# A change to a kernel

A Trainium2 kernel in raw Bass. Each change is traced through the code before it is run; then its result is given, and at the end why.

## The inputs

From the reference program:

~~~python
kernel_name = 'mk_decoder_preln_d2_seqx_r4_ca5b38'
~~~

The reference program's inputs, by name, type and shape:

~~~text
x: float32 [8, 112, 512]
ctx_2048: float32 [8, 375, 512]
mask_Bx1xSxS_fk0: float32 [8, 1, 112, 112]
mask_BxS2_bk0: bool [8, 375]
L0_attn_Wq: float32 [512, 32, 64]
L0_attn_bq: float32 [32, 64]
L0_attn_Wk: float32 [512, 8, 64]
L0_attn_bk: float32 [8, 64]
L0_attn_Wv: float32 [512, 8, 64]
L0_attn_bv: float32 [8, 64]
L0_attn_Wo: float32 [32, 64, 512]
L0_attn_bo: float32 [512]
L0_attn_sinks: float32 [32]
L0_xattn_Wq: float32 [512, 512]
L0_xattn_Wk: float32 [512, 512]
L0_xattn_Wv: float32 [512, 512]
L0_xattn_Wo: float32 [512, 512]
L0_xattn_gate: float32 [1, 32, 1, 1]
L0_ffn_router_logits: float32 [512, 8]
L0_ffn_gating_einsum: float32 [8, 2, 512, 512]
L0_ffn_linear: float32 [8, 512, 512]
L0_ffn_per_expert_scale: float32 [8]
L0_ffn_router_scale: float32 [512]
L1_attn_Wq: float32 [2048, 512]
L1_attn_Wk_down: float32 [64, 512]
L1_attn_Wk_up: float32 [512, 64]
L1_attn_Wv_down: float32 [96, 512]
L1_attn_Wv_up: float32 [512, 96]
L1_attn_k_anchor: float32 [512]
L1_attn_v_anchor: float32 [512]
L1_attn_Wo: float32 [512, 2048]
L1_ffn_amp_w: float32 [512, 512]
L1_ffn_amp_b: float32 [512]
L1_ffn_ph_w: float32 [512, 512]
L1_ffn_ph_b: float32 [512]
L1_ffn_ent_w: float32 [2, 512, 2048]
L1_ffn_ent_b: float32 [2, 2048]
L1_ffn_ent_pw: float32 [2, 2048, 512]
L1_ffn_ent_pb: float32 [2, 512]
L1_ffn_path_w: float32 [2, 2, 512, 512]
L1_ffn_path_b: float32 [2, 2, 512]
L1_ffn_phase: float32 [2, 2, 512]
L1_ffn_ln3_g: float32 [2, 512]
L1_ffn_ln3_b: float32 [2, 512]
L1_ffn_ln4_g: float32 [2, 512]
L1_ffn_ln4_b: float32 [2, 512]
~~~

## The kernel

This version passes the check below. Parts that the changes do not touch are left out, as marked.

~~~python
from contextlib import ExitStack
import numpy as np
import concourse.bass as bass
from concourse import mybir
F32 = mybir.dt.float32
U8 = mybir.dt.uint8
U32 = mybir.dt.uint32
ALU = mybir.AluOpType
ACT = mybir.ActivationFunctionType
AX = mybir.AxisListType
NBATCH = 8
S = 112
D = 512
SC = 375
KC = 125
UB = 2
NU = NBATCH // UB
UT = UB * S
FMIN = float(np.finfo(np.float32).min)
NT = NBATCH * S // 128
# ... lines 21 to 23 left out
class Sems:
# ... lines 25 to 32 left out
    def up(self, name, key, by=1):
        self.n[name] = self.n.get(name, 0) + by
        assert (name, key) not in self.value, (name, key)
        self.value[name, key] = self.n[name]
        return self.of(name), by
    def landed(self, name, key):
        return self.up(name, key, 16)
    def at(self, name, key):
        return (self.of(name), 0) if self.counting else (self.of(name), self.counted[name, key])
    def again(self):
        self.counted, self.value, self.n, self.counting = self.value, {}, {}, False
class Waits:
    def __init__(self, e):
        self.e, self.seen = e, {}
    def wait_ge(self, sem, value):
        if value > self.seen.get(sem.name, 0):
            self.seen[sem.name] = value
            self.e.wait_ge(sem, value)
# ... lines 51 to 53 left out
    def wait_ge(self, *a, **k):
        return self
    indirect_dma_start = matmul = transpose = activation = tensor_tensor = tensor_scalar = scalar_tensor_tensor = wait_ge
    tensor_reduce = tensor_copy = bn_stats = bn_aggr = reciprocal = memset = dma_start = wait_ge
def spread(main, fill, cost):
    out, spent, k = [], 0.0, 0
    every = sum(cost(s) for s in main) / max(1e-9, sum(cost(s) for s in fill)) if fill else 0.0
    due = 0.0
    for s in main:
        out.append(s)
        spent += cost(s)
        while k < len(fill) and due + cost(fill[k]) * every / 2 <= spent:
            out.append(fill[k])
            due += cost(fill[k]) * every
            k += 1
    return out + fill[k:]
CST = {}
def constants():
    parts = []
    def add(name, a):
        at = sum(p.shape[1] for p in parts)
# ... lines 75 to 116 left out
    add("first", np.tile(SLOTS * np.arange(8), (128, 1)))
# ... lines 118 to 130 left out
COST = {"turn": 0.45, "kq0": 1.6, "vp0": 1.75, "s0": 1.3, "p0": 0.42, "v0": 0.8, "w0": 6.9,
        "pj": 1.55, "rt": 0.4, "vx": 1.75, "ck": 2.55, "cv": 3.5, "xs": 0.45, "xc": 0.65, "xt": 0.42, "xct": 0.45,
# ... lines 133 to 135 left out
def cost(step):
    return COST.get(step[0], 0.0)
def rows(st, bs):
    return [("stats", st, b) for b in bs] + [("scale", st, b) for b in bs] + [("turn", st, b) for b in bs]
def norms(st, bs):
    return [("stats", st, b) for b in bs] + [("scale", st, b) for b in bs]
def turns(st, bs):
    return [("turn", st, b) for b in bs]
def expert_rows(bs):
    out = [("scale", 2, bs[0])]
    for b in bs[1:]:
        out += [("scale", 2, b), ("turn", 2, b - 1)]
    return out + [("turn", 2, bs[-1])]
def project0(u):
    return [("kq0", u, c) for c in range(2)] + [("vp0", u, i) for i in range(UB)] + [("kq0", u, c) for c in range(2, 10)]
def attend0(n):
    at = [(m // 4, m % 4) if 0 <= m < 4 * NU else None for m in (n, n - 1, n - 2)]
    here, behind, last = at
# ... lines 154 to 163 left out
    if last:
        out.append(("w0", *last))
# ... lines 166 to 168 left out
def projectx(u):
    out, behind = [], None
    for c in range(4):
        for which in range(2):
            out.append(("pj", u, c, which))
            if behind:
                out.append(("rt", *behind))
            behind = (u, c, which)
    return out + [("rt", *behind)]
def context(b):
    return [("ck", b, c) for c in range(4)] + [("cv", b, t) for t in range(3)]
TASKS = [(b, c, kind) for b in range(NBATCH) for c in range(4) for kind in ("own", 0, 1)]
GAP = {"own": 3.0, 0: 6.5, 1: 5.0}
def shifts(n):
    if n >= len(TASKS):
        return []
    b, c, kind = TASKS[n]
    return [("xm", b, c, k) for k in range(3)] if kind == "own" else [("cm", b, c, kind, r) for r in (0, 2)]
def attendx():
    gaps = []
    for n in range(len(TASKS) + 3):
        turns, tail, mine = [], [], shifts(n)
        if 2 <= n < len(TASKS) + 2:
            b, c, kind = TASKS[n - 2]
            turns = [("xt", b, c, par) for par in range(2)] if kind == "own" else [("xct", b, c, kind, t) for t in range(3)]
        head = []
        for k in range(3):
            head += mine[k:k + 1] + turns[k:k + 1]
        if n < len(TASKS):
            b, c, kind = TASKS[n]
            if kind == 0:
                head.append(("xe", b, c))
            head += [("ce", b, c, kind, r) for r in (0, 2)] if kind != "own" else []
        if 2 <= n < len(TASKS) + 2 and TASKS[n - 2][2] == "own":
            tail.append(("xm", *TASKS[n - 2][:2], 3))
        if n >= 3:
            b, c, kind = TASKS[n - 3]
            tail += [("xv", b, c, par) for par in range(2)] if kind == "own" else [("xcv", b, c, kind, t) for t in range(3)]
            if kind == 1:
                tail.append(("xu", b, c))
        gaps.append((head, tail))
    for b in range(NBATCH):
        for k, step in ((2, ("xd", b)), (3, ("xr", b)), (4, ("xb", b)), (5, ("xw", b))):
            head, tail = gaps[min(12 * (b + 1) + k, len(gaps) - 1)]
            if step[0] in ("xd", "xr") or 12 * (b + 1) + k >= len(gaps):
                tail.append(step)
            else:
                head.append(step)
            if step[0] == "xw":
                tail.append(("stats", 2, b))
    return gaps
# ... lines 220 to 254 stand in the diff
        for s in head + tail:
            out += [s] + at_end.get(s, [])
    return out
def experts():
    out = [("load", "front", 3), ("load", "we", 0), ("load", "w1s", 0), ("scale", 2, 7), ("turn", 2, 7), ("route",)] + part([3]) + [("rank",)]
    out += part(range(4, FRONT)) + [("ea", 0, k) for k in range(FRONT)] + [("put", b) for b in range(NBATCH)]
    out += [("load", "experts", 0), ("load", "rows", 0), ("load", "we", 1), ("load", "rows", 1), ("load", "rows", 2), ("load", "we", 2)]
    out += [("bt", 0), ("pc", 0), ("pc", 2)]
    for j in range(NBLK + 1):
        if j < NBLK:
            out += [("gu", j), ("load", "gu", j + 3)]
        if j == NBLK - 1:
            out += [("load", "back", 1), ("load", "w1q", 0)]
        if j + 1 < NBLK:
            out += [("bt", j + 1), ("load", "rows", j + 3)]
        if j:
            out += [("dn", j - 1), ("load", "dn", j + 2), ("load", "y", j - 1)]
        if j == NBLK - 2:
            out += [("load", "back", 0), ("load", "w1q", 3)]
        if j == NBLK - 1:
            out += [("ea", 0, k) for k in range(FRONT, 16)]
    return out + part(range(FRONT, 16)) + [("get", 0), ("get", 1)]
def project1(u):
    return [("td", u, 0), ("td", u, 1), ("ku", u, 0), ("ku", u, 1)] + [("vp1", u, i) for i in range(UB)] + [
        ("kq1", u, c) for c in range(8)]
def attend1(n):
    at = [(m // 4, m % 4) if 0 <= m < 4 * NU else None for m in (n, n - 1, n - 2)]
    here, behind, last = at
    out = []
    if here:
        out += [("s1", *here), ("c1", *here, 0)]
    if behind:
        out += [("p1", *behind, r) for r in range(2)]
    if here:
        out.append(("c1", *here, 1))
    if last:
        out.append(("w1", *last))
    if behind:
        out += [("v1", *behind, r) for r in range(2)]
    if here:
        out.append(("d1", *here))
    return out
def pace1(step):
    return float(step[0] == "d1") if step[0] in ("p1", "s1", "c1", "v1", "d1", "w1") else cost(step)
def readout():
    out, waves = [], (2, 3, 6, 7)
    for b in range(NBATCH + 3):
        if b + 1 < NBATCH:
            out += [("turn", 4, b + 1)]
        if b == 0:
            out += norms(4, (2,))
        if 1 <= b <= NBATCH:
            out.append(("t5", b - 1))
        if b < NBATCH:
            out += [("r5", b)]
            if b + 2 < NBATCH:
                out += [("load", "c5t", b + 2)]
            if 0 < b < NBATCH - 2:
                out += norms(4, (b + 2,))
# ... lines 314 to 317 left out
        if 1 <= b <= NBATCH:
            out.append(("v5", b - 1))
            if b + 1 < NBATCH:
                out += [("load", "c5", b + 1)]
        if b in waves:
            out += [("sine", waves.index(b))]
        if b >= 3:
            out += [("turn", 5, b - 3)] if b - 3 < NBATCH - 1 else []
        if 2 <= b < NBATCH + 2:
            out += norms(5, (b - 2,))
    return out + [("turn", 5, NBATCH - 1)]
def products():
    out = []
    for k in range(16):
        out += part([k], 1) + [("wc", 1, m) for m in (0, 2)] * (k == 15)
# ... lines 333 to 335 left out
        if k % 4 == 3:
            out.append(("load", "rest", (1, 2, 0, 3)[k // 4]))
    return out
def pace0(step):
    if step[0] in ("p0", "s0", "v0", "m0", "w0", "d0"):
        return 2.0 - step[-1] if step[0] == "d0" else 0.0
    return cost(step)
def build_order():
    out = [("load", "x", 0), ("load", "cst", 0), ("load", "w0k", 0), ("load", "w0q", 0), ("load", "w0v", 0), ("load", "row", 0)]
    out += [("load", "x", 1)] + [("load", "w0q", n) for n in range(1, 4)] + [("load", "x", 2), ("load", "x", 3), ("load", "w0o", 0)]
    out.append(("load", "fill", 0))
    kq, begin = [("kq0", 0, c) for c in range(10)], attend0(0)
    out += rows(0, (0, 1)) + kq[:4] + [("vp0", 0, 0), ("first", 0), ("bo", 0), ("vp0", 0, 1), ("bo", 1)] + kq[4:6]
    out += begin[:3] + norms(0, (2, 3)) + kq[6:8] + begin[3:4] + kq[8:9] + turns(0, (2, 3)) + kq[9:] + begin[4:]
    out += [("bo", 2), ("bo", 3)]
    for u in range(NU - 1):
        nxt = project0(u + 1)
        if u + 2 < NU:
            bs = (2 * u + 4, 2 * u + 5)
            if u == 0:
                out += nxt[:4]
                nxt = nxt[4:]
            nxt = norms(0, bs) + nxt[:4] + turns(0, bs) + nxt[4:]
        else:
            nxt = norms(1, (0, 1)) + nxt[:4] + turns(1, (0, 1)) + norms(1, (2, 3)) + nxt[4:] + turns(1, (2, 3))
        out += spread([s for n in range(u == 0, 4) for s in attend0(4 * u + n)], nxt, pace0)
    out += [("load", "wx", n) for n in range(4)] + [("load", "ct", 0)]
    out += attend0(4 * NU - 4)
    out += spread([s for n in range(4 * NU - 3, 4 * NU + 2) for s in attend0(n)],
                  projectx(0) + [("zeros", 0), ("vx", 0)] + [("ck", 0, c) for c in range(4)], pace0)
    out += [("load", "mask", 0), ("load", "vanch", 0)] + [("cv", 0, t) for t in range(3)] + [("load", "ct", 1)]
    out += cross() + [("scale", 2, 6), ("turn", 2, 6)]
    out += experts()
    out += [("load", "w1q", 1), ("mix", 0), ("stats", 3, 0), ("mix", 1), ("stats", 3, 1), ("scale", 3, 0), ("scale", 3, 1), ("get", 2), ("get", 3)]
    out += [("load", "w1q", 2), ("wc", 0, 0), ("wc", 0, 2), ("get", 4), ("get", 5)] + turns(3, (0, 1)) + project1(0)[:6]
    kq = project1(0)[6:]
    out += kq[:1] + [("mix", 2), ("get", 6)] + kq[1:2] + [("mix", 3), ("get", 7)] + norms(3, (2, 3)) + kq[2:3] + [("mix", 4)]
    out += kq[3:4] + [("mix", 5)] + kq[4:5] + turns(3, (2, 3)) + [("mix", 6)]
    begin = attend1(0)
    out += [("mix", 7)] + begin[:-1] + kq[5:7] + begin[-1:] + kq[7:] + [("load", "w1o", n) for n in (2, 3, 0, 1)] + [("load", "mu", 0)]
    for u in range(NU):
        nxt = project1(u + 1) if u + 1 < NU else []
        if u + 2 < NU:
            bs = (2 * u + 4, 2 * u + 5)
            nxt = norms(3, bs) + nxt[:6] + turns(3, bs) + nxt[6:]
        if u == NU - 1:
            out += [("load", "c5t", 0), ("load", "ent", 1, 1), ("load", "c5t", 1), ("load", "ent", 1, 2)]
            nxt = norms(4, (0, 1)) + turns(4, (0,))
        out += spread([s for n in range(u == 0, 4) for s in attend1(4 * u + n)], nxt, pace1)
    out += [("load", "c5", 0), ("load", "c5", 1), ("mu",)]
    out += attend1(4 * NU) + attend1(4 * NU + 1)
    out += [("load", "ent", 1, 0), ("load", "ent", 1, 3), ("load", "rows2a", 0)]
    steps, fill = products(), readout()
    n, m = steps.index(("ent", 1, 14, 0)), fill.index(("v5", NBATCH - 1)) + 1
    out += spread(steps[:n], fill[:m], cost)
    n2 = steps.index(("ent", 1, 15, 0))
    out += fill[m:-4] + steps[n:n2] + fill[-4:-1] + steps[n2:] + fill[-1:]
    out += [("load", "rows2b", 0)]
# ... lines 394 to 401 left out
    steps = [(l, part, t) for l in range(2) for part in range(2) for t in range(NT)]
    last = len(steps) - 1
    out.append(("turnh", 0, *steps[0]))
    for n, s in enumerate(steps):
        if n + 4 < NT:
            out.append(("wave", n + 4))
        if n == NT:
            out += [("load", "xf", t) for t in range(NT)]
        if 2 * NT <= n < 3 * NT:
            out.append(("xf", n - 2 * NT))
        if n + 1 < len(steps):
            out.append(("turnh", n + 1, *steps[n + 1]))
        out.append(("prod", n, *s))
        if n:
            out.append(("fin", n - 1, *steps[n - 1]))
    out.append(("fin", last, *steps[last]))
    return out + [("load", "out", t) for t in range(NT)]
# ... lines 419 to 421 left out
def psum_use(step, late):
    k, a = step[0], step[1:]
    if k == "turn":
        at = {0: ALL if a[1] < 2 else ANY, 1: ANY if a[1] < 2 else LOW, 2: LOW, 3: ANY, 4: (5, 6, 7),
              5: (4 + a[1] % 2,)}[a[0]]
        return at, 1, [("xT", a)]
    if k in ("kq0", "kq1", "ku"):
        return ALL if k == "kq0" and a[0] == 0 and a[1] < 6 else ANY, 1, [("rope_in", (k, *a))]
# ... lines 430 to 444 left out
    anyx = LOW if late else ANY
    if k == "pj":
        return anyx, 1, [("pj", a)]
    if k == "rt":
        return anyx, 1, [("rsin", a)]
    if k == "vx":
        return anyx, 1, [("vx", a)]
    if k in ("ck", "cv"):
        return anyx, 1, [(("even_out", "odd_out")[a[1] % 2], step)]
    if k == "xs":
        return (0, 1, 2, 3), 4, [("masked", a)] * 4
    if k == "xc":
# ... lines 457 to 499 left out
def place(order):
    bank, past = {}, {}
    taken, frees = [-1] * 8, [None] * 8
    late = False
    for n, step in enumerate(order):
        late = late or step == ("load", "mask", 0)
        group = step[0] == "ent" and step[2] not in chunk_starts(step[1])
        may, count, events = psum_use(step, late)
        if not count:
            continue
        got = list(may) if len(may) == count else sorted(may, key=lambda m: (taken[m], m))[:count]
# ... lines 511 to 516 left out
RSIZE = 18784
LQS, LOS = [1, 2, 6, 8], [0, 3, 4, 9]
GROUPS = [(3, 7, 8), (0, 1, 2), (4, 6, 9)]
def program(nc, a, out):
    with ExitStack() as ctx:
# ... lines 522 to 524 left out
        up, at, landed = sems.up, sems.at, sems.landed
# ... lines 526 to 528 left out
        x = sb("x", [128, NBATCH, D])
        xT = sb("xT", [128, 4, NBATCH * S])
        W = sb("W", [128, WSLOTS, 2048])
        R = sb("R", [128, RSIZE])
# ... lines 533 to 535 left out
        st = sb("st", [128, NBATCH, 6])
        mv = sb("mv", [128, NBATCH, 2])
        rstd = sb("rstd", [128, NBATCH])
        veps = sb("veps", [128, NBATCH])
# ... lines 540 to 572 left out
        def two(t):
            return t.rearrange("p (b n) -> p b n", b=UB)
# ... lines 575 to 579 left out
        for z in range(2):
            Q.append(carve(16 * UT).rearrange("p (c a n) -> p c a n", c=8, a=2))
            K.append(carve(4 * UT).rearrange("p (c a n) -> p c a n", c=2, a=2))
            V.append(carve(UB * 512).rearrange("p (b h n) -> p b h n", b=UB, h=8))
# ... lines 584 to 587 left out
        PT = [carve(448) for _ in range(3)] + [row[:, 1096:1544]]
# ... lines 589 to 605 left out
        MK = carve(NBATCH * S).rearrange("p (b n) -> p b n", b=NBATCH)
        SX = carve(2 * 896).rearrange("p (z n) -> p z n", z=2)
        P = [by4(carve(1500)) for _ in range(3)]
        PX = [carve(448) for _ in range(3)] + [X1[:, 7644:8092], row[:, 0:448], row[:, 448:896]]
        Vc = [X1[:, 3072 * z:3072 * z + 3072].rearrange("p (t n) -> p t n", t=3) for z in range(2)]
        KcT.append(by4(X1[:, 6144:7644]))
        ctx_task = [t for t in TASKS if t[2] != "own"]
# ... lines 613 to 620 left out
        XN2 = carve(NBATCH * D).rearrange("p (b n) -> p b n", b=NBATCH)
# ... lines 622 to 628 left out
        rt = R[:, RSIZE - 9 * D - 24 * 64:RSIZE - 9 * D].rearrange("p (z n) -> p z n", z=24)
# ... lines 630 to 632 left out
        slot_no, expert_no = rt[:, 12, 0:16].bitcast(U32), rt[:, 12, 16:16 + MORE].bitcast(U32)
        def gate_up(g, k, lo):
            return W[:, GROUPS[g][k // 2], (k % 2) * 1024 + lo:(k % 2) * 1024 + lo + 128]
        xs_rows = nc.dram_tensor("xs_rows", (NBLK * SLOTS, D), F32, kind="Internal").ap()
        ys_rows = nc.dram_tensor("ys_rows", (NBLK * SLOTS, D), F32, kind="Internal").ap()
# ... lines 638 to 640 left out
        LV = carve(2 * UB * 512).rearrange("p (z b n) -> p z b n", z=2, b=UB)
# ... lines 642 to 685 left out
        def parts_of(t):
            out, f = [], 128 * t
            while f < 128 * t + 128:
# ... lines 689 to 692 left out
        def rsl(r, n):
            return rt[0:S, n, :].rearrange("p (b n) -> p b n", b=8)
# ... lines 695 to 697 left out
        for n, step in enumerate([s for s in order if s[0] == "scale" and s[1] != 2]):
            key = step[1:]
            slot_of[key], slot_past[key] = n % 2, last_of[n % 2]
            last_of[n % 2] = ("turned", key)
        def normed(st_, b):
            return XN2[0:S, b, :] if st_ == 2 else xn[0:S, slot_of[st_, b], :]
        def x_ready(st_, b):
            u, i = b // UB, b % UB
# ... lines 706 to 710 left out
        def rope_of(step):
            k, u, c = step
            z = u % 2
            if k == "kq0" and c < 2:
                bk = CL("bk")
                return K[z][:, c], "k0cos", "k0sin", [bk[:, 2 * c + n:2 * c + n + 1] for n in range(2)], T4a
            if k == "kq0":
# ... lines 718 to 723 left out
        ropes = [s for s in order if s[0] in ("kq0", "ku", "kq1")]
        rope_before = dict(zip(ropes[1:], ropes))
        pts = [s for s in order if s[0] == "p0"]
        pt_slot = {s: n % 4 for n, s in enumerate(pts)}
        lps = [s for s in order if s[0] == "p1"]
        lp_slot = {s: n % 4 for n, s in enumerate(lps)}
        pxs = [s for s in order if s[0] in ("xt", "xct")]
        px_of = {s: PX[n % 6] for n, s in enumerate(pxs)}
        rts = [s[1:] for s in order if s[0] == "pj"]
        rt_slot = {s: n % 3 for n, s in enumerate(rts)}
        rt_past = {s: rts[n - 3] for n, s in enumerate(rts) if n >= 3}
        def out_of(step, which):
            return at(("even_out", "odd_out")[which % 2], step)
        def tensor(e, w):
# ... lines 738 to 749 left out
            def turnh(n, l, part, t_):
                m = bank(("turnh", n, l, part, t_))
# ... lines 752 to 755 left out
            def rows_of(st_, u):
                for i in range(UB):
                    w.wait_ge(*at("xT", (st_, u * UB + i)))
                return slice(u * UT, (u + 1) * UT)
            def kq0(u, c):
                m = bank(("kq0", u, c))
# ... lines 762 to 768 left out
                o.then_inc(*up("proj", ("kq0", u, c)))
            def vp0(u, i):
                m, b = bank(("vp0", u, i)), u * UB + i
# ... lines 772 to 775 left out
                o.then_inc(*up("proj", ("vp0", u, i)))
            def s0(u, n):
                bank(("s0", u, n))
                i, g, z = n // 2, n % 2, u % 2
                for j in range(4):
                    w.wait_ge(*at("rope", ("kq0", u, g)))
                    w.wait_ge(*at("rope", ("kq0", u, 2 + 4 * g + j)))
# ... lines 783 to 812 left out
            def pj(u, c, which):
                m = bank(("pj", u, c, which))
# ... lines 815 to 819 left out
                o.then_inc(*up("proj", ("pj", u, c, which)))
            def rot(u, c, which):
                m = bank(("rt", u, c, which))
                w.wait_ge(*at("pj", (u, c, which)))
                e.matmul(PS[:, m, 0:UT], C("rot"), RT[:, rt_slot[u, c, which], 0, :], start=True, stop=True).then_inc(
                    *up("proj", ("rt", u, c, which)))
            def vx(b):
                m = bank(("vx", b))
# ... lines 828 to 831 left out
                o.then_inc(*up("proj", ("vx", b)))
            def ck(b, c):
                m = bank(("ck", b, c))
# ... lines 835 to 839 left out
                o.then_inc(*up("context", ("ck", b, c)))
            def cv(b, t):
                m = bank(("cv", b, t))
# ... lines 843 to 847 left out
                o.then_inc(*up("context", ("cv", b, t)))
            def xs(b, c):
                bank(("xs", b, c))
                z, i = (b // UB) % 2, b % UB
                w.wait_ge(*at("qm", (b // UB, c)))
                w.wait_ge(*at("ropex", (b // UB, c, 1)))
# ... lines 854 to 858 left out
                o.then_inc(*up("scores", ("xs", b, c)))
            def xc(b, c, par):
                bank(("xc", b, c, par))
                z, i = (b // UB) % 2, b % UB
                w.wait_ge(*at("qm", (b // UB, c)))
                w.wait_ge(*out_of(("ck", b, c), c))
                for r in range(4):
                    ro = slice(32 * r, 32 * r + 32)
                    o = e.matmul(PS[0:S, r, 0:SC], QM[z][ro, c, par, bcol(i)], KcT[b % 2][ro, c, :], start=True, stop=True)
                    if r % 2:
                        o.then_inc(*up("scores", ("xc", b, c, par, r)))
# ... lines 870 to 882 left out
            def xv(b, c, par):
                if par == 0 and (b or c):
                    w.wait_ge(*at("ou", (b, c - 1) if c else (b - 1, 3)))
                w.wait_ge(*at("vx", (b,)))
# ... lines 887 to 892 left out
            def xcv(b, c, par, t_):
                s = ("xct", b, c, par, t_)
                w.wait_ge(*out_of(s, turned_by(s)))
                w.wait_ge(*out_of(("cv", b, t_), t_))
# ... lines 897 to 906 left out
            def xb(b):
                bank(("xb", b))
                w.wait_ge(*at("rT", (b,)))
                for c in range(4):
                    for n, m in enumerate(bank_of["xb", b]):
# ... lines 912 to 922 left out
            def route():
                m = bank(("route",))
                w.wait_ge(*at("wr2", 3))
                for b in range(NBATCH):
# ... lines 927 to 930 left out
            def rank():
# ... lines 932 to 934 left out
                chosen = rt[0:S, 5, :]
# ... lines 936 to 965 left out
            def td(u, n):
# ... lines 967 to 971 left out
                o.then_inc(*up("proj", ("td", u, n)))
            def ku(u, c):
# ... lines 974 to 978 left out
                o.then_inc(*up("proj", ("ku", u, c)))
            def vp1(u, i):
                m = bank(("vp1", u, i))
                w.wait_ge(*at("td", (u, 1)))
                e.matmul(PS[0:S, m, :], LT[0:96, 1, bcol(i)], vu_w, start=True, stop=True).then_inc(*up("proj", ("vp1", u, i)))
            def kq1(u, c):
# ... lines 985 to 991 left out
                o.then_inc(*up("proj", ("kq1", u, c)))
# ... lines 993 to 1063 left out
            def amp(t):
                bank(("amp", t))
                w.wait_ge(*at("d_ampph", 0))
                for b, *_ in parts_of(t):
                    w.wait_ge(*at("xT", (5, b)))
                for n, m in enumerate(bank_of["amp", t]):
# ... lines 1070 to 1072 left out
            def prod(n, l, part, t):
                m = bank(("prod", n, l, part, t))
                w.wait_ge(*at("xT", ("h", n)))
                if part == 0:
# ... lines 1077 to 1080 left out
                wk = W[:, (7, 9)[l] if part == 0 else 1 + l, :].rearrange("p (k n) -> p k n", k=4)
# ... lines 1082 to 1084 left out
            do = {"turn": turn, "turnh": turnh, "kq0": kq0, "vp0": vp0, "s0": s0, "p0": p0, "v0": v0, "w0": w0,
                  "pj": pj, "rt": rot, "vx": vx, "ck": ck, "cv": cv, "xs": xs, "xc": xc, "xt": xt, "xct": xct, "xv": xv,
# ... lines 1087 to 1092 left out
        def vector(e, w):
# ... lines 1094 to 1114 left out
            def rope_in(k, u, c):
                m = bank_of[k, u, c][0]
                _, cos, sin, (ba, bb), T4 = rope_of((k, u, c))
                A, B = two(PS[:, m, 0:UT]), two(PS[:, m, UT:2 * UT])
                w.wait_ge(*at("proj", (k, u, c)))
# ... lines 1120 to 1122 left out
                e.scalar_tensor_tensor(two(T4[:, 0, :]), A, ba, over(C(cos), UB), ALU.add, ALU.mult)
                e.scalar_tensor_tensor(two(T4[:, 1, :]), B, bb, over(C(sin), UB), ALU.add, ALU.mult).then_inc(
                    *up("rope_half", (k, u, c)))
                e.scalar_tensor_tensor(two(T4[:, 2, :]), B, bb, over(C(cos), UB), ALU.add, ALU.mult)
                e.scalar_tensor_tensor(two(T4[:, 3, :]), A, ba, over(C(sin), UB), ALU.add, ALU.mult).then_inc(
                    *up("rope_in", (k, u, c)))
            def vp0(u, i):
                w.wait_ge(*at("proj", ("vp0", u, i)))
# ... lines 1131 to 1167 left out
            def w0(u, n):
                b = u * UB + n // 2
                add(("w0", u, n), b, at("x", ("w0", u, n - 1)) if n % 2 else at("bo", b))
            def rot(u, c, which):
                r, m = rt_slot[u, c, which], bank_of["rt", u, c, which][0]
                w.wait_ge(*at("proj", ("rt", u, c, which)))
                if (u, c, which) in rt_past:
                    w.wait_ge(*at("ropex", rt_past[u, c, which]))
                e.tensor_tensor(two(RT[:, r, 2, :]), two(PS[:, m, 0:UT]), over(C(("qxsin", "kxsin")[which]), UB),
                                ALU.mult).then_inc(*up("rsin", (u, c, which)))
            def ck(b, c):
                if c % 2:
                    w.wait_ge(*at("context", ("ck", b, c)))
                    e.tensor_copy(KcT[b % 2][:, c, :], PS[:, bank_of["ck", b, c][0], 0:SC]).then_inc(
                        *up("odd_out", ("ck", b, c)))
            def cv(b, t):
                if t % 2:
                    w.wait_ge(*at("context", ("cv", b, t)))
                    w.wait_ge(*at("zeros", f"c{b % 2}"))
                    e.tensor_copy(pairs(Vc[b % 2][0:KC, t, :]), by_pair(PS[0:KC, bank_of["cv", b, t][0], :])).then_inc(
                        *up("odd_out", ("cv", b, t)))
            def xm(b, c, piece):
                v3 = SX[0:S, c % 2, :].rearrange("p (h n) -> p h n", h=8)
                sm = sx[0:S, c % 2]
                if piece == 0:
                    w.wait_ge(*at("scores", ("xs", b, c)))
# ... lines 1194 to 1210 left out
            def cm(b, c, par, r):
# ... lines 1212 to 1214 left out
                w.wait_ge(*at("scores", ("xc", b, c, par, r + 1)))
# ... lines 1216 to 1245 left out
            def xw(b):
                add(("xw", b), b, at("x", ("w0", b // UB, 2 * (b % UB) + 1)))
            def route():
                def r8(n):
                    return rsl(rt, n)
# ... lines 1251 to 1253 left out
                s8 = rt[0:S, 8, :]
# ... lines 1255 to 1283 left out
            def rank():
                def small8(n, lo=0, hi=8):
                    return rt[:, 13, 8 * n + lo:8 * n + hi]
                def r8(n):
                    return rsl(rt, n)
# ... lines 1289 to 1293 left out
                s8 = rt[0:S, 8, :]
                total, extra, base, past, both = (small8(n) for n in range(5))
# ... lines 1296 to 1299 left out
                wide = rt[:, 14, 0:48].rearrange("p (b n) -> p b n", n=6)
                e.tensor_tensor(wide, total.unsqueeze(2).to_broadcast([128, 8, 6]), C("full").unsqueeze(1).to_broadcast([128, 8, 6]), ALU.is_gt).then_inc(*own())
                settled()
                e.tensor_reduce(extra, wide, AX.X, ALU.add).then_inc(*own())
                settled()
                wide = rt[:, 15, :].rearrange("p (b n) -> p b n", n=8)
                e.tensor_tensor(wide, experts8(extra), C("lower").rearrange("p (b n) -> p b n", n=8), ALU.mult).then_inc(*own())
# ... lines 1307 to 1311 left out
                e.tensor_tensor(both, C("first"), base, ALU.subtract).then_inc(*own())
                e.scalar_tensor_tensor(past, extra, float(SLOTS), base, ALU.mult, ALU.add).then_inc(*own())
# ... lines 1314 to 1320 left out
                two_of = rt[0:S, 18:20, :]
                e.tensor_tensor(two_of, rt[0:S, 3:5, :], rt[0:S, 17, :].unsqueeze(1).to_broadcast([S, 2, 64]),
                                ALU.mult).then_inc(*own())
                settled()
                e.tensor_reduce(rt[0:S, 20, 0:16], two_of.rearrange("p z (b n) -> p z b n", n=8), AX.X, ALU.add).then_inc(*own())
                settled()
                e.tensor_copy(slot_no[0:S, :], rt[0:S, 20, 0:16]).then_inc(*up("slot_no", 0))
                wide = rt[:, 21:23, :].rearrange("p z n -> p (z n)")[:, 0:8 * MORE].rearrange("p (j n) -> p j n", n=8)
# ... lines 1329 to 1331 left out
                e.tensor_reduce(rt[:, 20, 16:16 + MORE], wide, AX.X, ALU.add).then_inc(*own())
                settled()
                e.tensor_scalar(expert_no, rt[:, 20, 16:16 + MORE], 7.0, None, ALU.min).then_inc(*up("expert_no", 0))
# ... lines 1335 to 1345 left out
                e.tensor_scalar(rt[0:S, 10, 0:8], s8[:, 56:64], 0.0, None, ALU.is_le).then_inc(*own())
                settled()
                e.tensor_tensor(s8[:, 56:64], s8[:, 56:64], rt[0:S, 10, 0:8], ALU.add).then_inc(*own())
# ... lines 1349 to 1355 left out
                e.tensor_tensor(two_of, rt[0:S, 3:5, :], rt[0:S, 11, :].unsqueeze(1).to_broadcast([S, 2, 64]),
                                ALU.mult).then_inc(*own())
                settled()
                e.tensor_reduce(rt[0:S, 23, 0:16], two_of.rearrange("p z (b n) -> p z b n", n=8), AX.X, ALU.add).then_inc(
# ... lines 1360 to 1377 left out
            def mix(b):
                w.wait_ge(*at("weights", 0))
                for n in range(2):
# ... lines 1381 to 1383 left out
                    e.scalar_tensor_tensor(x[0:S, b, :], G[0:S, 2 * (b % 4) + n, :], rt[0:S, 23, 8 * n + b:8 * n + b + 1],
                                           x[0:S, b, :], ALU.mult, ALU.add).then_inc(*up(*(("x", ("mix", b)) if n else ("half", b))))
            def vp1(u, i):
                w.wait_ge(*at("proj", ("vp1", u, i)))
# ... lines 1388 to 1423 left out
            def w1(u, n):
                b = u * UB + n // 2
                add(("w1", u, n), b, at("x", ("w1", u, n - 1) if n % 2 else ("mix", b)))
            def mask5():
                w.wait_ge(*at("d_mu", 0))
                w.wait_ge(*at("scores", ("s1", NU - 1, 3)))
                w.wait_ge(*at("values", ("v1", NU - 2, 3, 1)))
# ... lines 1431 to 1455 left out
            def ea(l, k):
# ... lines 1457 to 1460 left out
                if k == 0:
                    if l:
                        w.wait_ge(*at("p_turned", ("p1", NU - 1, 3, 1)))
# ... lines 1464 to 1485 left out
            def v5(b):
                w.wait_ge(*at("values", ("v5", b)))
                w.wait_ge(*at("x", ("w1", b // UB, 2 * (b % UB) + 1)))
# ... lines 1489 to 1491 left out
            def pc(m):
                w.wait_ge(*at("d_put", (NBATCH - 1, 1)))
# ... lines 1494 to 1525 left out
            def prod(n, l, part, t):
# ... lines 1527 to 1529 left out
                e.tensor_tensor(y, PS[:, bank_of["prod", n, l, part, t][0], :], y, ALU.add).then_inc(*up("y", (n,)))
# ... lines 1531 to 1537 left out
                e.scalar_tensor_tensor(y, y, mv[:, t, 0:1], rb(f"g{3 + part}{l}"), ALU.subtract, ALU.mult).then_inc(
                    *up("gained", n))
            def fin(n, l, part, t):
                last = (l, part) == (1, 1)
                w.wait_ge(*at("gained", n))
                w.wait_ge(*at("rstd", ("h", n)))
                if last:
                    w.wait_ge(*at("x_beta", t))
                    to, of = amp_at(t), amp_at(t)
                else:
                    w.wait_ge(*at("turned", ("h", n)))
                    w.wait_ge(*at("biased", n))
                    to, of = H[:, t, :], rb(f"b{3 + part}{l}")
                e.scalar_tensor_tensor(to, TS[:, n % 4, :], rstd[:, t:t + 1], of, ALU.mult, ALU.add).then_inc(
                    *up("x", ("fin", t)) if last else up("h", n))
            def first(n):
# ... lines 1554 to 1557 left out
            do = {"first": first, "stats": stats, "scale": scale, "vp0": vp0, "m0": m0, "d0": d0, "p0": p0, "v0": v0, "w0": w0, "rt": rot,
                  "ck": ck, "cv": cv, "xm": xm, "cm": cm, "xt": xt, "xct": xct, "xd": xd, "xb": xb, "xw": xw,
# ... lines 1560 to 1562 left out
            for step in order:
                if step[0] in ("kq0", "ku", "kq1"):
# ... lines 1565 to 1567 left out
        def scalar(e, w):
# ... lines 1569 to 1577 left out
            def turnh(n, l, part, t):
                w.wait_ge(*at("turned", ("h", n)))
                e.activation(xT[:, :, tcol(t)], by4(PS[:, bank_of["turnh", n, l, part, t][0], :]), ACT.Copy).then_inc(
# ... lines 1581 to 1598 left out
            def pj(u, c, which):
                w.wait_ge(*at("proj", ("pj", u, c, which)))
                w.wait_ge(*at("rope", ("kq0", NU - 1, 9)))
                if (u, c, which) in rt_past:
                    w.wait_ge(*at("ropex", rt_past[u, c, which]))
                e.activation(RT[:, rt_slot[u, c, which], 0, :], PS[:, bank_of["pj", u, c, which][0], 0:UT], ACT.Copy).then_inc(
                    *up("pj", (u, c, which)))
            def vx(b):
                w.wait_ge(*at("proj", ("vx", b)))
                w.wait_ge(*at("zeros", f"x{b % 2}"))
                e.activation(pairs(VX[b % 2][0:S, :]), by_pair(PS[0:S, bank_of["vx", b][0], :]), ACT.Copy).then_inc(
                    *up("vx", (b,)))
            def ck(b, c):
                if c % 2 == 0:
                    w.wait_ge(*at("context", ("ck", b, c)))
                    e.activation(KcT[b % 2][:, c, :], PS[:, bank_of["ck", b, c][0], 0:SC], ACT.Copy).then_inc(
                        *up("even_out", ("ck", b, c)))
            def cv(b, t):
                if t % 2 == 0:
                    w.wait_ge(*at("context", ("cv", b, t)))
                    w.wait_ge(*at("zeros", f"c{b % 2}"))
                    e.activation(pairs(Vc[b % 2][0:KC, t, :]), by_pair(PS[0:KC, bank_of["cv", b, t][0], :]),
                                 ACT.Copy).then_inc(*up("even_out", ("cv", b, t)))
# ... lines 1622 to 1624 left out
            def ce(b, c, par, first):
                if b >= 2:
                    w.wait_ge(*at("onorm", (b - 2, 1)))
                w.wait_ge(*at("cmax", (b, c, par, first)))
                for r in (first, first + 1):
# ... lines 1630 to 1651 left out
            def first(n):
                w.wait_ge(*at("d_row", 0))
                e.activation(tg[:, :], RW("gate", 128), ACT.Tanh).then_inc(*up("tg", 0))
            def route():
                w.wait_ge(*at("r_shift", 0))
                e.activation(rt[0:S, 6, :], rt[0:S, 6, :], ACT.Exp).then_inc(*up("r_exp", 0))
# ... lines 1658 to 1667 left out
            def td(u, n):
                m = (64, 96)[n]
                w.wait_ge(*at("proj", ("td", u, n)))
# ... lines 1671 to 1681 left out
            def p1(u, n, r):
                if r == 0:
                    w.wait_ge(*at("x", ("mix", NBATCH - 1)))
# ... lines 1685 to 1700 left out
            def pc(m):
                w.wait_ge(*at("d_put", (NBATCH - 1, 1)))
# ... lines 1703 to 1732 left out
            do = {"first": first, "turn": turn, "turnh": turnh, "m0": m0, "v0": v0, "pj": pj, "vx": vx, "ck": ck, "cv": cv, "xe": xe,
# ... lines 1734 to 1738 left out
        def gpsimd(e, w):
            def power(key, b):
                w.wait_ge(*at("veps", key))
                w.wait_ge(*at("mhalf", 0))
                hi = 128 if key[0] == "h" else S
                e.tensor_tensor(rstd[0:hi, b:b + 1], veps[0:hi, b:b + 1], mhalf[0:hi, 0:1], ALU.pow).then_inc(*up("rstd", key))
# ... lines 1745 to 1748 left out
            def scale(st_, b):
                if st_ == 0 and b >= 2 * UB:
# ... lines 1751 to 1757 left out
            def rope(k, u, c):
                dst, _, _, _, T4 = rope_of((k, u, c))
# ... lines 1760 to 1763 left out
            def rot(u, c, which):
                r = rt_slot[u, c, which]
                w.wait_ge(*at("pj", (u, c, which)))
                e.tensor_tensor(two(RT[:, r, 1, :]), two(RT[:, r, 0, :]), over(C(("qxcos", "kxcos")[which]), UB),
# ... lines 1768 to 1778 left out
            def zeros_first():
                w.wait_ge(*at("attended", ("w0", NU - 2, 3)))
                w.wait_ge(*at("rope", ("kq0", NU - 1, 9)))
                e.memset(VX[0], 0.0).then_inc(*up("zeros", "x0"))
            def zeros():
                w.wait_ge(*at("x", ("w0", NU - 1, 3)))
# ... lines 1785 to 1787 left out
            def route():
                w.wait_ge(*at("var", 0))
                for n in range(8):
                    e.memset(rsl(rt, 9)[:, :, n:n + 1], 8.0 - n).then_inc(*up("rank", n))
                e.tensor_tensor(rt[0:S, 8, 8:16], rt[0:S, 8, 0:8], mhalf[0:S, 0:8], ALU.pow).then_inc(*up("rms", 0))
# ... lines 1793 to 1799 left out
            def get(b):
                for z in range(2):
                    w.wait_ge(*at(f"d_y{z}", NBLK - 1 - (NBLK - 1 - z) % 2))
                if b >= 4:
                    w.wait_ge(*at("x", ("mix", b - 4)))
                for n in range(2):
                    e.indirect_dma_start(G[0:S, 2 * (b % 4) + n, :], None, ys_rows,
                                         bass.IndirectOffsetOnAxis(slot_no[0:S, 8 * n + b:8 * n + b + 1], 0)).then_inc(
                        *landed(f"d_get{b % 4}", (b, n)))
# ... lines 1809 to 1823 left out
            def turnh(n, l, part, t):
# ... lines 1825 to 1831 left out
                w.wait_ge(*at("entb", l) if part == 0 else at("pb", (l, 2)))
                e.tensor_tensor(TS[:, n % 4, :], H[:, t, :], rb(f"entpb{l}" if part == 0 else f"pb{l}0"), ALU.add).then_inc(
                    *up("biased", n))
            def xf(t):
                w.wait_ge(*at("d_xf", NT - 1))
                e.tensor_tensor(amp_at(t), amp_at(t), rb("b41"), ALU.add).then_inc(*up("x_beta", t))
            e.memset(mhalf[:, :], -0.5).then_inc(*up("mhalf", 0))
            do = {"bo": bo, "scale": scale, "d0": d0, "rt": rot, "route": route, "put": put, "get": get, "bcomb": bcomb, "wave": wave, "paths": paths,
                  "turnh": turnh, "xf": xf}
            for step in order:
                if step[0] == "stats":
                    power(step[1:], step[2])
                elif step[0] in ("kq0", "ku", "kq1"):
                    rope(*step)
                elif step[0] == "prod":
                    power(("h", step[1]), step[4])
                elif step == ("zeros", 0):
                    zeros_first()
                elif step == ("load", "mask", 0):
                    zeros()
                elif step[0] in do:
                    do[step[0]](*step[1:])
        def sync(e, w):
            def put(name, key, *pairs):
                for n, (d, s) in enumerate(pairs):
                    e.dma_start(d, s).then_inc(*landed(name, key if n == len(pairs) - 1 else (key, n)))
            chosen = []
            def expert_load(what, j, source):
                g = GROUPS[j % 3]
                if what == "gu":
                    put(f"d_gu{j % 3}", j, *((W[:, g[z]:g[z] + 1, :], source[:, z:z + 1, :]) for z in range(2)))
                else:
                    put(f"d_dn{j % 3}", j, (W[:, g[2]:g[2] + 1, :], source[:, 2:3, :]))
            def load(what, *k):
                n = k[-1]
                if what == "x":
                    put(f"d_x{n}", 0, (x[0:S, n * UB:(n + 1) * UB, :], a["x"][:, n * UB:(n + 1) * UB, :]))
                elif what == "cst":
                    put("d_cst", 0, (cst[:, :], a["consts"]), (col[:, :], a["cols"]))
                elif what == "row":
                    put("d_row", 0, (row[:, 0:1096], a["rows"][:, 0:1096]))
                elif what in ("w0k", "w0v"):
                    z = int(what == "w0v")
                    put("d_" + what, 0, (W[:, 4 + z, :], a["w0kv"][:, z, :]))
                elif what == "w0q":
                    put(f"d_q{n}", "w0q", (W[:, n:n + 1, :], a["w0q"][:, n:n + 1, :]))
                elif what == "w0o":
                    put("d_w0o", 0, (W[:, 6:10, :], a["w0o"]))
                elif what == "wx":
# ... lines 1881 to 1887 stand in the diff
                    put("d_mask", 0, (MK[0:S], a["mask"]))
                elif what == "vanch":
                    put("d_vanch", 0, (row[:, 1096:1608], a["rows"][:, 1096:1608]))
                elif what == "fill":
                    put("d_fill", 0, *((xs_rows[896 * z:896 * z + 896, :], a["x"].rearrange("p b n -> (p b) n")) for z in range(3)))
# ... lines 1893 to 1899 stand in the diff
                        w.wait_ge(*at("attended", ("xw", 7)))
                        put("d_ent0", 0, (W[:, pw, :], a["entpw"][0][:, 0, :]))
                    elif n == 0:
                        put("d_ent0", "w", (W[:, wt, :], a["entwT"][0][:, 0, :]))
                    else:
                        put(f"d_ent{n}", 0, (W[:, wt, :], a["entwT"][0][:, n, :]), (W[:, pw, :], a["entpw"][0][:, n, :]))
                elif what == "back":
                    w.wait_ge(*at("upped", NBLK - 3 + n))
                    put("d_ent3", 0 if n else "w", (W[:, ent_at(0, 3)[n], :], a[("entwT", "entpw")[n]][0][:, 3, :]))
                elif what == "we":
                    w.wait_ge(*at("attended", ("xw", 7)) if n == 0 else at("product", (0, 4 * n + 3)))
                    if n:
                        w.wait_ge(*at("ent_sum", (0, 4 * n + 3)))
                    expert_load("gu", n, a["we"][n])
                    expert_load("dn", n, a["we"][n])
                elif what == "experts":
                    w.wait_ge(*at("expert_no", 0))
                    if not sems.counting:
                        for j in range(MORE):
                            chosen.append(nc.values_load(
                                expert_no[0:1, j:j + 1], engines=[mybir.EngineType.SP], min_val=0, max_val=7,
                                skip_runtime_bounds_check_because="a count of comparisons, at most 7 by the minimum taken"))
                elif what in ("gu", "dn"):
                    if n < NBLK:
                        w.wait_ge(*at("upped" if what == "gu" else "expert", n - 3))
                        expert_load(what, n, a["we"][n if n < FIRST else 0 if sems.counting else chosen[n - FIRST]])
                elif what == "rows":
                    if n < NBLK:
                        w.wait_ge(*at("d_put", (NBATCH - 1, 1)))
                        if n >= 3:
                            w.wait_ge(*at("b_turned", n - 3))
                        put(f"d_rows{n % 3}", n, (XB[:, n % 3, :], xs_rows[SLOTS * n:SLOTS * n + SLOTS, :]))
                elif what == "y":
                    w.wait_ge(*at("y_out", (n,)))
                    put(f"d_y{n % 2}", n, (ys_rows[SLOTS * n:SLOTS * n + SLOTS, :], Y[:, n % 2, :]))
                elif what == "w1q":
                    w.wait_ge(*(at("upped", NBLK - 2), at("expert", NBLK - 2), at("upped", NBLK - 1), at("expert", NBLK - 3))[n])
                    if n in (1, 2):
                        w.wait_ge(*at("d_get1", (1, 1)) if n == 1 else at("d_get3", (3, 1)))
                    put(f"d_q{n}", "w1q", (W[:, LQS[n]:LQS[n] + 1, :], a["w1q"][:, n:n + 1, :]))
                elif what == "w1s":
                    w.wait_ge(*at("attended", ("xw", 7)))
                    put("d_w1s", 0, (W[:, 5, 0:1664], a["w1s"]))
                elif what == "w1o":
                    w.wait_ge(*at("d_get3", (7, 1)))
                    if n >= 2:
# ... lines 1946 to 1950 left out
                elif what == "ent":
                    l, j = k
                    wt, pw = ent_at(l, j)
                    w.wait_ge(*at("proj", ("kq1", NU - 1, 7)))
                    if j in (0, 3):
                        w.wait_ge(*at("attended", ("w1", NU - 1, 3)))
                    put(f"d_ent{j}", l, (W[:, wt, :], a["entwT"][l][:, j, :]), (W[:, pw, :], a["entpw"][l][:, j, :]))
                elif what == "rest" and n < 3:
                    last = 4 * (1, 2, 0, 3).index(n) + 3
                    w.wait_ge(*at("product", (1, last)))
                    w.wait_ge(*at("ent_sum", (1, last)))
# ... lines 1962 to 1969 left out
                elif what == "c5t":
                    w.wait_ge(*at("scores", ("r5", n - 2) if n >= 2 else ("s1", NU - 2, 3)))
                    put(f"d_c5t{n % 2}", n, (C5[:, n % 2], a["ctxT"][n]))
                elif what == "c5":
                    w.wait_ge(*at("values", ("v5", n - 2)) if n >= 2 else at("scores", ("s1", NU - 1, 3)))
                    put(f"d_c5{n % 2}", n, (M5[0:KC, n % 2], a["ctx"][n]))
                elif what == "rows2a":
                    w.wait_ge(*at("x", ("w1", NU - 1, 3)))
                    put("d_rows2a", 0, (RA, a["rows2"][:, 0:6, :]))
                elif what == "rows2b":
                    w.wait_ge(*at("x", ("v5", NBATCH - 1)))
# ... lines 1981 to 1989 left out
            for step in order:
                if step[0] == "load":
                    load(*step[1:])
# ... lines 1993 to 1998 left out
        def _(e):
            sync(e, Waits(e))
        @block.tensor
        def _(e):
            tensor(e, Waits(e))
        @block.vector
        def _(e):
            vector(e, Waits(e))
        @block.scalar
        def _(e):
            scalar(e, Waits(e))
        @block.gpsimd
        def _(e):
# ... lines 2012 to 2067 left out
def kernel(**inputs):
# ... lines 2069 to 2072 left out
    aps = {k: nc.dram_tensor("in_" + k, v.shape, mybir.dt.from_np(v.dtype), kind="ExternalInput").ap()
           for k, v in arrays.items()}
    out = nc.dram_tensor("out", (NBATCH * S, D), F32, kind="ExternalOutput").ap()
    program(nc, aps, out)
    r = run(nc, [{"in_" + k: v for k, v in arrays.items()}], core_ids=[0])
    return np.ascontiguousarray(r.results[0]["out"].reshape(NBATCH, S, D))
~~~

## The check

Each version is built for the chip and then run in the instruction-level simulator with its race detector on. The run must end, and the outputs must be finite and agree with the reference within bounds. A version can fail by a data race, a semaphore race, a deadlock, NaN or inf, wrong values, a read of memory that it has not written, or a refusal by the build. The simulator fills memory that was never written with NaN and refuses most reads of bytes that still belong to an earlier tile.

## Change 1, to the kernel above

~~~diff
--- before.py
+++ after.py
@@ -220,35 +220,54 @@
 def part(ks, l=0):
     return [("ent", l, k, m) for k in ks for m in (0, 2)]
 FRONT = 12
+def weave(gaps):
+    todo = []
+    for u in range(1, NU):
+        todo += [(24 * u + 3 * c - 2, [("pj", u, c, 0), ("pj", u, c, 1), ("rt", u, c, 0), ("rt", u, c, 1)]) for c in range(4)]
+        if u + 1 < NU:
+            bs = (2 * u + 2, 2 * u + 3)
+            todo.append((24 * u + 14, norms(1, bs) + turns(1, bs)))
+    for b in range(1, NBATCH):
+        n = 12 * b
+        todo += [(n - 2, [("ck", b, 0)]), (n - 1, [("ck", b, 1)]), (n, [("vx", b)])]
+        todo += [(n + 1 + t, [("cv", b, t)]) for t in range(3)] + [(n + 4, [("ck", b, 2)]), (n + 6, [("ck", b, 3)])]
+    todo.sort(key=lambda item: item[0])
+    late = expert_rows(range(6))
+    extra = [0.0] * len(TASKS)
+    for n in range(len(TASKS) - 10, len(TASKS) - 4):
+        extra[n] += sum(cost(s) for s in late) / 6
+    own = [sum(cost(s) for part in gaps[n] for s in part) for n in range(len(TASKS))]
+    fills = [[] for _ in TASKS]
+    whole = sum(own) + sum(extra) + sum(cost(s) for _, steps in todo for s in steps)
+    unit = 1.02 * whole / sum(GAP[t[2]] for t in TASKS)
+    room = [unit * GAP[t[2]] - own[n] - extra[n] for n, t in enumerate(TASKS)]
+    at, next_ct = len(TASKS) - 1, {}
+    for limit, steps in todo[::-1]:
+        spent = sum(cost(s) for s in steps)
+        if steps[0][0] in ("ck", "cv"):
+            limit = min(limit, next_ct.get(steps[0][1] + 1, limit))
+        at = min(at, limit)
+        while at > 0 and room[at] < spent / 2:
+            at -= 1
+        room[at] -= spent
+        fills[at] = steps + fills[at]
+        if steps[0][0] in ("ck", "cv"):
+            next_ct[steps[0][1]] = at - 2
+    for b in range(2, NBATCH):
+        last = max(n for n, steps in enumerate(fills) for s in steps if s[0] in ("ck", "cv") and s[1] == b - 1)
+        fills[last].append(("load", "ct", b))
+    last = max(n for n, steps in enumerate(fills) for s in steps if s[0] in ("ck", "cv", "vx"))
+    fills[last] += [("load", "front", j) for j in (1, 2, 0)]
+    for k, n in enumerate(range(len(TASKS) - 10, len(TASKS) - 4)):
+        fills[n] += late[k * len(late) // 6:(k + 1) * len(late) // 6]
+    return fills
 def cross():
     out, gaps = [], attendx()
-    for b in range(NBATCH):
-        fill = context(b + 1) + [("load", "ct", b + 2)] * (b + 2 < NBATCH) + [("vx", b + 1)] if b + 1 < NBATCH else [("load", "front", j) for j in (1, 2, 0)]
-        if b % UB == 0 and b // UB + 1 < NU:
-            nxt = projectx(b // UB + 1)
-            if b + 5 < NBATCH:
-                nxt = norms(1, (b + 4, b + 5)) + nxt + turns(1, (b + 4, b + 5))
-            first, nxt = nxt[:len(nxt) // 2], nxt[len(nxt) // 2:]
-            fill = fill + first if b else first + fill
-        elif b // UB + 1 < NU:
-            fill = fill + nxt
-        late = expert_rows(range(6)) if b == NBATCH - 1 else []
-        mine = range(12 * b, 12 * b + 12)
-        whole = sum(cost(s) for s in fill + late) + sum(cost(s) for n in mine for part in gaps[n] for s in part)
-        unit = whole / sum(GAP[TASKS[n][2]] for n in mine)
-        due = 0.0
-        for n in mine:
-            if n == mine[2]:
-                fill += late
-            out.append(("xs" if TASKS[n][2] == "own" else "xc", *TASKS[n][:2], *TASKS[n][2:][:TASKS[n][2] != "own"]))
-            due += unit * GAP[TASKS[n][2]]
-            head, tail = gaps[n]
-            due -= sum(cost(s) for s in head + tail)
-            some = []
-            while fill and (due > cost(fill[0]) / 2 or n == mine[-1]):
-                due -= cost(fill[0])
-                some.append(fill.pop(0))
-            out += head + some + tail
+    fills = weave(gaps)
+    for n, (b, c, kind) in enumerate(TASKS):
+        out.append(("xs", b, c) if kind == "own" else ("xc", b, c, kind))
+        head, tail = gaps[n]
+        out += head + fills[n] + tail
     h = part(range(5))
     at_end = {("xcv", 7, 3, 1, 2): h[:1], ("xr", 7): h[1:2], ("xb", 7): h[2:4], ("xw", 7): h[4:6]}
     for head, tail in gaps[len(TASKS):]:
@@ -1881,7 +1900,7 @@
                     w.wait_ge(*at("proj", ("kq0", NU - 1, 9)))
                     put(f"d_q{n}", "wx", (W[:, n:n + 1, :], a["wx"][:, n:n + 1, :]))
                 elif what == "ct":
-                    w.wait_ge(*at("context", ("cv", n - 1, 2)) if n else at("proj", ("kq0", NU - 1, 9)))
+                    w.wait_ge(*(at("context", ("ck", n - 1, 3)) if n > 1 else at("context", ("cv", 0, 2)) if n else at("proj", ("kq0", NU - 1, 9))))
                     put("d_ct", n, (CT, a["ctxT"][n]))
                 elif what == "mask":
                     w.wait_ge(*at("x", ("w0", NU - 1, 3)))
@@ -1893,7 +1912,7 @@
                 elif what == "front":
                     wt, pw = ent_at(0, n % 3)
                     if n == 1:
-                        w.wait_ge(*at("context", ("cv", 7, 2)))
+                        w.wait_ge(*at("context", ("ck", 7, 3)))
                         w.wait_ge(*at("proj", ("vx", 7)))
                         w.wait_ge(*at("values", ("xcv", 6, 3, 1, 2)))
                     if n == 3:
~~~

### Trace

1. Hunk by hunk.
   - `weave` is new. It assigns `pj`/`rt`, `norms`/`turns`, `ck`, `cv`, `vx`, `load ct`, `load front` and the late expert rows to 96 task gaps, and `cross` emits them. This reorders the traffic through CT, `KcT[b%2]`, `Vc[b%2]`, VX, RT, QM and xT.
   - `load ct` for n > 1 now waits on `("ck", n-1, 3)` instead of `("cv", n-1, 2)`.
   - `load front` with n == 1 now waits on `("ck", 7, 3)` instead of `("cv", 7, 2)`.

2. Is the emitted order the sorted order? `todo` is walked in reverse, `at = min(at, limit)` never rises, and `fills[at] = steps + fills[at]` prepends. Sorted order is therefore kept. Take b=1. The limits are ck0 at 10, ck1 at 11, vx at 12, cv0..2 at 13..15, ck2 at 16 and ck3 at 18. For b=7 they run from 82 to 90. So `ck b 3` is the last CT reader of every b from 1 to 7.

3. Is the new CT wait sufficient? Both `ck` and `cv` do `up("context", ...)` on PE matmuls. The Trainium skill's TensorE page says that MATMULs start and complete in program order. The value for `("ck", n-1, 3)` thus also covers `cv n-1 2`, which is earlier on PE. For n = 1 the old key `("cv", 0, 2)` stays, and b=0 is still emitted as four `ck` and then three `cv`. Both cases are covered.

4. Can the SP queue or PE block in a cycle? `load ct b` is appended to the gap of the last ck/cv of b-1. `next_ct[b] = at - 2`, finally set from `ck b 0`, keeps the b-1 steps at least two gaps ahead. The load's wait is therefore on an earlier PE step, and its consumer comes later. `front` is appended after the last context gap, at most 90. It waits on `ck 7 3`, `vx 7` and `xcv 6 3 1 2`. The last of these belongs to task 83 and sits in the tail of gap 86. None of them needs a later load. No cycle appears.

5. Does `front` overwrite weights still in use? The last projection is `pj 3 3`, with limit 24*3+9-2 = 79. It sorts before `ck 7 0` (82), so the `ck 7 3` count covers it, and `vx 7` is waited on by name.

6. Are the producers early enough?
   - `xc b c` is task 12b+3c+1 at the earliest. ck0 at 12b-2, ck1 at 12b-1, ck2 at 12b+4 (needed by 12b+7) and ck3 at 12b+6 (needed by 12b+10) all precede it.
   - `xcv b 0 0` is in gap 12b+4, and the cv steps are at 12b+1..3.
   - `xv b 0` is in gap 12b+3, and vx is at 12b.
   - `pj u c` is at 24u+3c-2, before task 24u+3c.
   - `turns(1, (4,5))` at 38 precedes `pj 2` (46) and `vx 4` (48). `turns(1, (6,7))` at 62 precedes `pj 3` (70) and `vx 6` (72).

   Moving a step earlier keeps these relations.

7. Can a step move too early and overwrite a double buffer? For KcT, `ck b c` replaces what `xc b-2 c` read in tasks up to 12(b-2)+3c+2. The margins are 20 gaps for c=0 (22 against 2 at b=2) and 19 for c=3 (30 against 11). For QM and K, two units apart, `pj 2 0` at 46 stands against task 14 (the last for b=1, c=0). These are wide.

8. Vc is narrower. `cv 2 0` has limit 25. The last reader of `Vc[0]` is `xcv(0,3,1,t)`, from task 11, in the tail of gap 14. The printed copy waits only on `("context", ("cv", b, t))` and the zeros, so safety rests on PE order: `cv 2 0` must land in gap 15 or later. VX is similar: `vx 2` has limit 24 and the reader `xv(0,3)` is in the tail of gap 12.

9. How far does the packing drift?
   - One context plus vx costs 4*2.55 + 3*3.5 + 1.75 = 22.45. Each unit of `projectx` costs 8*1.95 = 15.6.
   - The total is 7*22.45 + 3*15.6 + a few, about 209, over 96 gaps with 2% of the whole as slack. The mean room is near 2.2 to 2.3 per gap.
   - Gaps 91..95 cannot be used, so the fills spread nearly over 0..90, and `ck 1 0` drifts from 10 to about 0..2.
   - Ahead of `cv 2 0` stand the b=1 steps (22.45), `pj 1 0` and `pj 1 1` with their `rt` (7.8), two `ck` (5.1) and `vx 2` (1.75). That is about 37, or 16 gaps. `cv 2 0` then lands near 16..18, above 14, and `vx 2` lands just before it.
   - For b=3, another 30 of cost puts `cv 3 0` near 29..31, against a bound of 26.

   Some cost entries and the PE body of `cv` are left out, so the exact gap cannot be formed. The estimate clears the bound by about two gaps.

10. Does the changed `pj, pj, rt, rt` order break the three RT slots? `pj` waits on `ropex` of the entry three back. With groups of two, that entry belongs to a previous group whose `rt` is already emitted. For example, pj index 4 needs `ropex` of index 1, done in group 0. No deadlock, and the slot is guarded.

11. PSUM banks: `place` recomputes owners and waits from the new order, and `("load","mask",0)` still precedes `cross()`. `xs` keeps banks 0..3. No literal bank was tied to the removed loop.

12. Late expert rows: these go in gaps 86..91. `("stats", 2, 5)` is in gap 12*6+5 = 77, which is earlier. Their xT columns, b = 0..5, were last read by `vx 5` (limit 60) and `pj 2` (limit 55). The scaling of row 6 still follows `cross()`, and that of row 7 stays in `experts()`.

13. Forecast: the retargeted waits name the true last reader, the order is monotone, and the deadlines hold. The riskiest access is the copy of `cv 2 0` into `Vc[0]` against `xcv(0,3,1,t)`. It is closed by PE order together with `("context", ("cv", b, t))` so long as the packing keeps it past gap 14, as the estimate indicates. A data race there is the main alternative.

Verdict before the run: it passes the check (chance of passing: 75 in 100).

### Result

The version failed with a data race.

~~~text
RaceCondition: Single-core race (core 0)
WRITE(R) without proper synchronization with prior op READ(R) which is PE instruction #1691, but this WRITE is only synchronized with PE instructions through #1690.
Prior Instruction I-2714 :  PE Matmult wait:S[ou]>=2 out=[dt.float32@PS_set+3584:[[4096, 32], [1, 112]]] in=[dt.float32@row_set:[[1608, 112], [1, 112]], dt.float32@R_set+3200:[[18784, 112], [1, 32]]] start_tensor_calc=True stop_tensor_calc=False tile_size=(128, 32) tile_position=(0, 0) 
Current Instruction I-13493 : ACT Activation wait:S[proj]>=71 out=[dt.float32@R_set+2688:[[18784, 112], [64, 16], [48, 2], [1, 16]]] in=[dt.float32@PS_set+3072:[[4096, 112], [1, 512]], 0, 1, 0] func=ActivationFunctionType.Copy  update:S[vx]++1
~~~

## Trying a fix

The ACT write is `vx(2)` into `VX[0]` (`R_set+2688`). The PE read #1691 at 3200 is `xv(0, 2, 0)`: `S[ou]>=2` means `ou` of (0, 1), and 3200 is 512 columns in. `proj` 71 covers PE only through #1690, so the matmul of `vx` 2 likely ended gap 9, whose tail holds that `xv`. Step 9 put it near 16. `weave` caps every step from above, but `while at > 0` lets it drift down freely. A wait in ACT's `vx` would block the later exponentials that `xv` needs, so the order needs floors. The last `xv` of b-2 is in gap 12b-12, so `vx` starts at 12b-11. The last `xcv` is in 12b-10, so `cv` starts at 12b-9. `ck b 0` takes 12b-19 to leave the two-gap CT distance.

~~~diff
--- before.py
+++ after.py
@@ -243,10 +243,16 @@
     room = [unit * GAP[t[2]] - own[n] - extra[n] for n, t in enumerate(TASKS)]
     at, next_ct = len(TASKS) - 1, {}
-    for limit, steps in todo[::-1]:
+    lows, low = [], 0
+    for _, steps in todo:
+        kind, b = steps[0][:2]
+        if kind in ("ck", "cv", "vx") and b >= 2:
+            low = max(low, 12 * b - {"ck": 19, "vx": 11, "cv": 9}[kind])
+        lows.append(low)
+    for (limit, steps), low in zip(todo[::-1], lows[::-1]):
         spent = sum(cost(s) for s in steps)
         if steps[0][0] in ("ck", "cv"):
             limit = min(limit, next_ct.get(steps[0][1] + 1, limit))
         at = min(at, limit)
-        while at > 0 and room[at] < spent / 2:
+        while at > low and room[at] < spent / 2:
             at -= 1
         room[at] -= spent
~~~

`vx` 2 now starts at gap 13 and `cv` 2 at 15, after the last readers in the tails of 12 and 14. The floors rise along the sorted list and stay below every limit. `ck b+1 0` at 12b-7 or later leaves 12b-9 for context b. They also hold `ck` and `pj` past the readers of `KcT` and `QM`. Fuller gaps change the bank order; left-out waits or the late rows could hide a second fault. Chance of passing: 82 in 100.

The patched version passed the check.

The run confirms that the floors in `weave` close the race; the patched version was not run on a chip. It cures the fault by issuing the refills after the old readers, and gives up only some freedom to place steps early. The running maximum also holds back later-sorted `pj` and `norms` steps. The floors for `cv` and `ck` were not tested alone. The reads in `xv` and `xcv` and the write of `QM` stand in left-out lines; apart from the read of `VX[0]` in the message, these floors rest on names, waits and the order of the steps. ScalarE's `vx` still has no wait of its own on `xv`.

## Why change 1 failed

A refill that waits only on its own producer is safe here only if that producer's matmul follows, on PE, the last read of the old contents. Before the change, the loop put `vx(b+1)` within batch b's own gaps, behind all of `context(b+1)`. A chip would be harmed: its engines are ordered only by semaphores, so batch 0's later `xv` could use batch 2's values.

The trace in hindsight. Step 9 went wrong. Step 8 had the right place and bound ("`vx 2` has limit 24 and the reader `xv(0,3)` is in the tail of gap 12"). Step 9 then said "The estimate clears the bound by about two gaps", using a mean room per gap.

Above all, the only lower limit in the code was `at > 0`, so nothing enforced gap 13.

Step 7 reasons in the same way: its "wide" margins are measured from limits, not from placed gaps, though no run shows a failure of `ck`. Step 13's "closed by PE order" held only if the estimate did. It also named the copy into `Vc[0]` as the riskiest access, while the message reports the write into `VX[0]`.

To carry over. When a static scheduler may move a buffer's refill earlier and the refill waits only on its own producer, look for something that keeps that producer behind the last reader of the old contents, such as a lower bound; an average-cost estimate does not replace it.
